# A change to a kernel

A Trainium2 kernel in Tile. Each change is traced through the code before it is run; then its result is given, and at the end why.

## The reference

~~~python
import numpy as np
import jax
import jax.numpy as jnp
def _softmax(x, axis=-1):
    return jax.nn.softmax(x, axis=axis)
def _gelu(x):
    return jax.nn.gelu(x, approximate=True)
def _silu(x):
    return jax.nn.silu(x)
def _sigmoid(x):
    return jax.nn.sigmoid(x)
def _layernorm(x, axis=-1, eps=1e-5):
    m = jnp.mean(x, axis=axis, keepdims=True)
    v = jnp.var(x, axis=axis, keepdims=True)
    return (x - m) / jnp.sqrt(v + eps)
def _scatter_add(tgt, idx, src, axis=0):
    return tgt.at[idx].add(src)
def _segment_sum(src, seg, n):
    return jax.ops.segment_sum(src, seg, n)
kernel_name = 'mk_conv_preact_d2_conv_nchw384_d61436'
def setup_inputs(seed: int = 0):
    np.random.seed(seed)
    _w = jnp.asarray
    def _rec_inputs():
        import jax
        import jax.numpy as jnp
        _gk = jax.random.key(seed)
        x = -0.0003483 + 1 * jax.random.normal(jax.random.fold_in(_gk, 1), (1, 384, 192, 192), jnp.float32)
        return x
    x = _rec_inputs()
    def _L0_conv_setup():
        import jax, jax.numpy as jnp
        import numpy as np
        from jax import lax
        DIM = 384
        HEADS = 8
        DS = 2
        def _topk_softmax(attn, kk):
            idx = lax.top_k(attn, kk)[1]
            mask = jax.nn.one_hot(idx, attn.shape[-1], dtype=attn.dtype).sum(-2)
            return jax.nn.softmax(jnp.where(mask > 0, attn, -jnp.inf), axis=-1)
        key = jax.random.key(seed)
        ks = jax.random.split(key, 6)
        d = DIM
        x = jax.random.normal(ks[0], (1, d, 192, 192), jnp.float32)
        w_qkv = jax.random.normal(ks[1], (3 * d, d), jnp.float32) * 0.02
        b_qkv = jnp.zeros((3 * d,), jnp.float32)
        w_dw = jax.random.normal(ks[2], (3 * d, 1, 3, 3), jnp.float32) * 0.1
        b_dw = jnp.zeros((3 * d,), jnp.float32)
        w_proj = jax.random.normal(ks[3], (d, d), jnp.float32) * 0.02
        b_proj = jnp.zeros((d,), jnp.float32)
        temperature = jnp.ones((HEADS, 1, 1), jnp.float32)
        a1 = jnp.array([0.2], jnp.float32)
        a2 = jnp.array([0.2], jnp.float32)
        a3 = jnp.array([0.2], jnp.float32)
        a4 = jnp.array([0.2], jnp.float32)
        return {'x': x, 'w_qkv': w_qkv, 'b_qkv': b_qkv, 'w_dw': w_dw, 'b_dw': b_dw, 'w_proj': w_proj, 'b_proj': b_proj, 'temperature': temperature, 'a1': a1, 'a2': a2, 'a3': a3, 'a4': a4}
    _L0_conv_all = _L0_conv_setup()
    _L0_conv_in = {k: v for k, v in _L0_conv_all.items() if k in ('w_qkv', 'b_qkv', 'w_dw', 'b_dw', 'w_proj', 'b_proj', 'temperature', 'a1', 'a2', 'a3', 'a4', )}
    del _L0_conv_all
    def _L1_conv_setup():
        import jax, jax.numpy as jnp
        import numpy as np
        STRIDE = 1
        PAD = 3
        def _dwconv(x, w, stride, pad):
            C = x.shape[1]
            return jax.lax.conv_general_dilated(x, w, window_strides=(stride, stride), padding=[(pad, pad), (pad, pad)], dimension_numbers=('NCHW', 'OIHW', 'NCHW'), feature_group_count=C)
        key = jax.random.key(seed)
        k1, k2 = jax.random.split(key)
        x = jax.random.normal(k1, (16, 384, 64, 64), dtype=jnp.float32)
        k_sz = 7
        fan_out = 1 * k_sz * k_sz
        std = np.sqrt(2.0 / fan_out).astype(np.float32)
        weight = jax.random.normal(k2, (384, 1, k_sz, k_sz), dtype=jnp.float32) * std
        return {'x': x, 'weight': weight}
    _L1_conv_all = _L1_conv_setup()
    _L1_conv_in = {k: v for k, v in _L1_conv_all.items() if k in ('weight', )}
    del _L1_conv_all
    return {
        "x": x,
        "L0_conv_w_qkv": _L0_conv_in["w_qkv"],
        "L0_conv_b_qkv": _L0_conv_in["b_qkv"],
        "L0_conv_w_dw": _L0_conv_in["w_dw"],
        "L0_conv_b_dw": _L0_conv_in["b_dw"],
        "L0_conv_w_proj": _L0_conv_in["w_proj"],
        "L0_conv_b_proj": _L0_conv_in["b_proj"],
        "L0_conv_temperature": _L0_conv_in["temperature"],
        "L0_conv_a1": _L0_conv_in["a1"],
        "L0_conv_a2": _L0_conv_in["a2"],
        "L0_conv_a3": _L0_conv_in["a3"],
        "L0_conv_a4": _L0_conv_in["a4"],
        "L1_conv_weight": _L1_conv_in["weight"],
    }
def reference(x, L0_conv_w_qkv, L0_conv_b_qkv, L0_conv_w_dw, L0_conv_b_dw, L0_conv_w_proj, L0_conv_b_proj, L0_conv_temperature, L0_conv_a1, L0_conv_a2, L0_conv_a3, L0_conv_a4, L1_conv_weight):
    import jax
    import jax.numpy as jnp
    def _L0_conv_ref(x, w_qkv, b_qkv, w_dw, b_dw, w_proj, b_proj, temperature, a1, a2, a3, a4):
        import jax, jax.numpy as jnp
        import numpy as np
        from jax import lax
        DIM = 384
        HEADS = 8
        DS = 2
        def _topk_softmax(attn, kk):
            idx = lax.top_k(attn, kk)[1]
            mask = jax.nn.one_hot(idx, attn.shape[-1], dtype=attn.dtype).sum(-2)
            return jax.nn.softmax(jnp.where(mask > 0, attn, -jnp.inf), axis=-1)
        b, c, h, w = x.shape
        qkv = jnp.einsum('bchw,oc->bohw', x, w_qkv) + b_qkv[None, :, None, None]
        hs, ws = (h // DS, w // DS)
        qkv = qkv.reshape(b, 3 * c, hs, DS, ws, DS).max(axis=(3, 5))
        qkv = lax.conv_general_dilated(qkv, w_dw, (1, 1), 'SAME', feature_group_count=3 * c, dimension_numbers=('NCHW', 'OIHW', 'NCHW'))
        qkv = qkv + b_dw[None, :, None, None]
        q, k, v = jnp.split(qkv, 3, axis=1)
        hw = hs * ws
        C = c // HEADS
        q = q.reshape(b, HEADS, C, hw)
        k = k.reshape(b, HEADS, C, hw)
        v = v.reshape(b, HEADS, C, hw)
        q = q / jnp.clip(jnp.linalg.norm(q, axis=-1, keepdims=True), 1e-12)
        k = k / jnp.clip(jnp.linalg.norm(k, axis=-1, keepdims=True), 1e-12)
        attn = jnp.einsum('bhcn,bhdn->bhcd', q, k) * temperature[None]
        out = _topk_softmax(attn, C // 2) @ v * a1 + _topk_softmax(attn, C * 2 // 3) @ v * a2 + _topk_softmax(attn, C * 3 // 4) @ v * a3 + _topk_softmax(attn, C * 4 // 5) @ v * a4
        out = out.reshape(b, c, hs, ws)
        out = jax.nn.gelu(out, approximate=False)
        out = jnp.repeat(jnp.repeat(out, DS, axis=2), DS, axis=3)
        out = jnp.einsum('bchw,oc->bohw', out, w_proj) + b_proj[None, :, None, None]
        return out
    def _L1_conv_ref(x, weight):
        import jax, jax.numpy as jnp
        import numpy as np
        STRIDE = 1
        PAD = 3
        def _dwconv(x, w, stride, pad):
            C = x.shape[1]
            return jax.lax.conv_general_dilated(x, w, window_strides=(stride, stride), padding=[(pad, pad), (pad, pad)], dimension_numbers=('NCHW', 'OIHW', 'NCHW'), feature_group_count=C)
        w_sym = (weight + jnp.rot90(weight, k=1, axes=(2, 3)) + jnp.rot90(weight, k=2, axes=(2, 3)) + jnp.rot90(weight, k=3, axes=(2, 3))) * 0.25
        return _dwconv(x, w_sym, STRIDE, PAD)
    def _gn(v, G=32, eps=1e-5):
        B_, C_, H_, W_ = v.shape
        g = v.reshape(B_, G, C_ // G, H_, W_)
        m = jnp.mean(g, axis=(2, 3, 4), keepdims=True)
        s = jnp.var(g, axis=(2, 3, 4), keepdims=True)
        return ((g - m) / jnp.sqrt(s + eps)).reshape(v.shape)
    def _ln_c(v, eps=1e-6):
        m = jnp.mean(v, axis=1, keepdims=True)
        s = jnp.var(v, axis=1, keepdims=True)
        return (v - m) / jnp.sqrt(s + eps)
    def _ln_t(v, eps=1e-5):
        m = jnp.mean(v, axis=-1, keepdims=True)
        s = jnp.var(v, axis=-1, keepdims=True)
        return (v - m) / jnp.sqrt(s + eps)
    def _to_tokens(v):
        B_, C_, H_, W_ = v.shape
        return v.reshape(B_, C_, H_ * W_).transpose(0, 2, 1)
    def _from_tokens(t, like):
        B_, C_, H_, W_ = like.shape
        return t.transpose(0, 2, 1).reshape(B_, C_, H_, W_)
    x = x + _L0_conv_ref(_gn(x), L0_conv_w_qkv, L0_conv_b_qkv, L0_conv_w_dw, L0_conv_b_dw, L0_conv_w_proj, L0_conv_b_proj, L0_conv_temperature, L0_conv_a1, L0_conv_a2, L0_conv_a3, L0_conv_a4)
    x = x + _L1_conv_ref(_gn(x), L1_conv_weight)
    return x
~~~

## The kernel

This version passes the check below. Parts that the changes do not touch are left out, as marked.

~~~python
from contextlib import ExitStack
import concourse.bass as bass
import concourse.tile as tile
from concourse import mybir
from concourse.masks import make_identity
from concourse._compat import with_exitstack
F32 = mybir.dt.float32
AF = mybir.ActivationFunctionType
ALU = mybir.AluOpType
AX = mybir.AxisListType
P = 128
C = 384
KT = C // P
O3 = 3 * C
CT = O3 // P
HW = 192
PS = HW // 2
HEADS = 8
HC = C // HEADS
KKS = (HC // 2, HC * 2 // 3, HC * 3 // 4, HC * 4 // 5)
GROUPS = 32
GC = C // GROUPS
PR = 4
NB = PS // PR
# ... lines 25 to 32 left out
MEET = [
    [
        dt
        for dt in range(KT)
        if any(
            (TURN + ct * P + j) % C // HC in range(dt * P // HC, ((dt + 1) * P - 1) // HC + 1)
# ... lines 39 to 49 left out
KS = 7
TR = 32
NT = HW // TR
ED = 8
# ... lines 54 to 77 stand in the diff
@with_exitstack
def conv_preact_d2(
    ctx: ExitStack,
    tc: tile.TileContext,
    x: bass.AP,
    wqkvT: bass.AP,
    bqkv: bass.AP,
    wdw: bass.AP,
    bdw: bass.AP,
    wprojT: bass.AP,
    bproj: bass.AP,
    temp: bass.AP,
    a1: bass.AP,
    a2: bass.AP,
    a3: bass.AP,
    a4: bass.AP,
    w7: bass.AP,
    out: bass.AP,
):
    nc = tc.nc
    PSUM = bass.MemoryType.PSUM
    xv = x.rearrange("(t p) n -> p t n", p=P)
    const = ctx.enter_context(tc.tile_pool(name="const", bufs=1))
# ... lines 101 to 106 stand in the diff
    nc.vector.memset(ones, 1.0)
    halfneg = const.tile([P, KT], F32, name="halfneg")
    nc.vector.memset(halfneg, -0.5)
    halfpos = const.tile([P, 2 * KT], F32, name="halfpos")
    nc.vector.memset(halfpos, 0.5)
    gsel = const.tile([P, KT, C], F32, name="gsel")
    nc.gpsimd.memset(gsel, 1.0)
    for kt in range(KT):
        g = gsel[:, kt, :].rearrange("p (g j) -> p g j", j=GC)
        nc.gpsimd.affine_select(
            out=g, in_=g, compare_op=ALU.is_ge, fill=0.0, base=kt * P,
            pattern=[[-GC, GROUPS], [0, GC]], channel_multiplier=1,
        )
        nc.gpsimd.affine_select(
            out=g, in_=g, compare_op=ALU.is_ge, fill=0.0, base=GC - 1 - kt * P,
            pattern=[[GC, GROUPS], [0, GC]], channel_multiplier=-1,
        )
    hsel = const.tile([HEADS, C], F32, name="hsel")
    nc.gpsimd.memset(hsel, 1.0)
    hv = hsel.rearrange("p (g j) -> p g j", j=HC)
    nc.gpsimd.affine_select(
        out=hv, in_=hv, compare_op=ALU.is_equal, fill=0.0, base=0,
# ... lines 129 to 151 left out
    w7s = const.tile([P, KT, KS, KS], F32, name="w7s")
# ... lines 153 to 175 left out
        for kt in range(KT):
# ... lines 177 to 192 left out
    def along_free(dst, src, pool, name, tag=None, pin=lambda ins: ins):
# ... lines 194 to 204 left out
    ROW = (NT + 2) * (PS + 2)
    def row_tiles(pool, name, n):
        t = pool.tile([P, n * KT * ROW], F32, name=name)
        rows = [
# ... lines 209 to 212 left out
    vrows, rowbuf = row_tiles(rowp, "rows", 3)
# ... lines 214 to 243 left out
    spots = [rowbuf[:, k * 512 : (k + 1) * 512] for k in range(3 * KT * ROW // 512)]
# ... lines 245 to 252 left out
    keep = tc.keep_in_program_order
    with tc.tile_pool(name="stp", bufs=1) as stp, tc.tile_pool(name="xsp", bufs=5) as xsp:
# ... lines 255 to 314 left out
        mids = stp.tile([P, KT + 1], F32, name="mids0")
# ... lines 316 to 353 left out
        for kt in range(TWO):
            normed(kt, total(f"gs0_{kt}", 2, terms[kt]), mids[:, kt : kt + 1])
        for kt in range(TWO):
# ... lines 357 to 359 left out
        for lo, hi in ((0, 2 * C), (2 * C, O3)):
            for kt in range(TWO):
                nc.scalar.mul(wq[:, kt, lo:hi], wq[:, kt, lo:hi], rstd0[:, kt : kt + 1])
        def begin(i):
            b, ct, g = begun_qk[i]
            ps = next(large)
            rows = held[b].rearrange("p t (r c) -> p t r c", c=HW)
# ... lines 367 to 380 left out
        kt = TWO
        mid = mids[:, kt : kt + 1]
# ... lines 383 to 404 left out
        stats0, settled = normed(kt, ps, mid)
# ... lines 406 to 426 left out
    with tc.issue_after(loaded):
        whole = (C - TURN) // P
# ... lines 429 to 431 left out
        over = C - TURN - whole * P
        nc.sync.dma_start(wp[0:over, whole], wprojT[C - over :])
        nc.sync.dma_start(wp[over:P, whole], wprojT[0:TURN])
    sumd = const.tile([P, CT], F32, name="sumd")
    with tc.issue_after(settled):
        nc.vector.tensor_reduce(sumd, wd, AX.X, ALU.add)
    negb = const.tile([P, CT], F32, name="negb")
    bdb = const.tile([P, CT], F32, name="bdb")
    def fill(dst, ct, *shape):
# ... lines 441 to 443 left out
        src = ones[:, 0:n]
        if len(shape) == 2:
            src = src.rearrange("p (a b) -> p a b", b=shape[1])
        nc.scalar.mul(dst, src, negb[:, ct : ct + 1])
    def row_borders(tiles):
        for ct, t in enumerate(tiles):
# ... lines 450 to 456 stand in the diff
    def image_rows(ct, b, t0, nt):
        return bass.AP(
            x.tensor,
            x.offset + (ct * P * HW + t0 * TR + b * RB) * HW,
            [[HW * HW, P], [TR * HW, nt], [1, RB * HW]],
        )
    def convolve(i, t0, ct, xb, pin):
        b, rows = order[i], place(i)
        o = (2 * KT + ct) * P
        ps = pv.tile([P, UT, 512], F32, name=f"pv{b}_{t0}_{ct}", tag="pv")
        for u in range(UT):
            for kt in range(KT):
                pin(
                    nc.tensor.matmul(
                        ps[:, u, 0 : RB * HW], wq[:, kt, o : o + P], xb[:, u, kt, :],
# ... lines 472 to 474 left out
        pin(
            nc.vector.tensor_reduce(
                rows[ct][:, 1 + t0 : 1 + t0 + UT, 1 : PS + 1],
                ps[:, :, 0 : RB * HW].rearrange("p u (a w b) -> p u w a b", a=2, b=2),
                AX.XY,
# ... lines 480 to 483 left out
    def depthwise_v(i, ct, dys, pin=lambda ins: ins):
        b = order[i % NBC]
        if (i, ct) not in vbs:
            tag = f"vlast{i}" if i >= NBC - 1 else "vb"
            vbs[i, ct] = vp.tile(
                [P, NT, PS], F32, name=f"vb{i}_{ct}", tag=tag, bufs=KT if i >= NBC - 1 else 2 * KT
            )
        dst = vbs[i, ct]
        for dy in dys:
            r = b + dy - 1
            t0 = 1 + r // NBC
            rows = place(i + dy - 1)[ct]
            for j in range(3):
                src = rows[:, t0 : t0 + NT, j : j + PS]
                w = wd[:, 2 * KT + ct, 3 * dy + j : 3 * dy + j + 1]
                if (i, ct) in begun:
                    pin(nc.vector.scalar_tensor_tensor(dst, src, w, dst, ALU.mult, ALU.add))
                else:
                    begun.add((i, ct))
                    pin(
                        nc.vector.tensor_scalar(
                            dst, src, w, bdb[:, 2 * KT + ct : 2 * KT + ct + 1], ALU.mult, ALU.add
                        )
                    )
    with ExitStack() as bx:
        padp = bx.enter_context(tc.tile_pool(name="padp", bufs=1))
        qkp = bx.enter_context(tc.tile_pool(name="qkp", bufs=5))
# ... lines 511 to 516 stand in the diff
                keep(
                    nc.gpsimd.tensor_copy(
                        bass.AP(
                            g.tensor,
                            g.offset + (GP + ED - 1) * ED,
                            [g.ap[0], [ED, KS], [GP * ED, KS], [GP * ED + 1, ED]],
                        ),
                        w7s[:, kt].unsqueeze(3).to_broadcast([P, KS, KS, ED]),
# ... lines 525 to 527 left out
                cs = slice(kt * P, (kt + 1) * P)
                for i in range(1, WIN - 1):
                    f = row_of(i)
                    for k in range(2):
                        keep(nc.gpsimd.dma_start(
                            wt[k, f : f + ED, cs].rearrange("f c n -> c f n"),
                            bass.AP(
                                g.tensor,
                                g.offset + (k * GP * ED + i - 1) * ED,
                                [g.ap[0], [GP * ED, ED], [1, ED * ED]],
                            ),
                        ))
                    if i % 2 == 0:
                        yield
# ... lines 542 to 549 stand in the diff
                        )
        rings = [
# ... lines 552 to 555 left out
        def pinned(ins):
            keep(ins)
            while ins.ins.engine == mybir.EngineType.PE and between and next(between[0], between) is between:
                between.pop(0)
            return ins
        def pooled(b, ct, xb, taps):
            rows = xb.rearrange("p t (r c) -> p t r c", c=HW)
            t = ring[ct]
            r0 = 1 + b % 3 * PR
            for g in range(3):
                begun, there = sums_qk.pop((b, ct, g), (None, False))
                ps = begun
                if not there:
                    ps = next(large)
                    if begun is not None:
                        nc.scalar.copy(ps, begun)
# ... lines 572 to 601 left out
        def bordered(b, ct):
            t = ring[ct]
            row = slice(1, PS + 1)
# ... lines 605 to 610 left out
        def depthwise(b, ct, dst, pin):
            r0 = b % 3 * PR
            acc = sum_bank(b)[:, 0:C].rearrange("p (r c) -> p r c", c=PS)
            for tap in range(9):
                i, j = divmod(tap, 3)
                src = ring[ct][:, r0 + i : r0 + i + PR, j : j + PS]
# ... lines 617 to 692 left out
        def transposed(b, ct, dst):
# ... lines 694 to 700 left out
            flat = dst.rearrange("p h w -> p (h w)")
# ... lines 702 to 706 left out
            waiting.append(squared(b, ct, flat))
# ... lines 708 to 714 left out
        def unit(b, ct, tap):
# ... lines 716 to 718 left out
            dst = begun_dw[b, ct]
            flat = dst.rearrange("p h w -> p (h w)")
            r0 = b % 3 * PR
            i, j = divmod(tap, 3)
            src = ring[ct][:, r0 + i : r0 + i + PR, j : j + PS]
# ... lines 724 to 730 left out
            else:
                part = parts[turn_of_part % len(parts)]
# ... lines 733 to 749 left out
        def summed_up():
            for b in range(1, NB):
                for ct in (1, 2, 3, 5):
                    dst = begun_dw.pop((b, ct))
                    r0 = b % 3 * PR
                    acc = sum_bank(b)[:, 0:C].rearrange("p (r c) -> p r c", c=PS)
                    before = dst
                    for tap in range(AHEAD_TAPS[ct], 9):
                        i, j = divmod(tap, 3)
                        src = ring[ct][:, r0 + i : r0 + i + PR, j : j + PS]
# ... lines 760 to 791 left out
        flat = more.rearrange("p k n -> p (k n)")
# ... lines 793 to 857 left out
        for b in range(2):
            xb = held.pop(b)
            for ct in range(2 * KT):
                dst, taps = None, iter(())
                if b > 0:
                    dst = qkp.tile([P, PR, PS], F32, name=f"qk{b}_{ct}", tag="qk")
# ... lines 864 to 890 left out
        def share(n):
            b, pair, half = groups[n]
            product(bank_of(n), combos[:, pair, 0], mixes[half][:, 2], True)
            keep(nc.scalar.copy(shared5[n % 2], bank_of(n)[:, 0:HN]))
        def base(n):
            b, pair, half = groups[n]
            product(bank_of(n), wq_of(0, 2 * pair), block_of(xbs[b], 0, 0, half), True)
            keep(nc.scalar.copy((bank_b0, bank_b1)[n % 2][:, 0:HN], bank_of(n)[:, 0:HN]))
        def second(n):
            b, pair, half = groups[n]
# ... lines 901 to 918 left out
        for n, (b, pair, half) in enumerate(groups):
# ... lines 920 to 982 left out
            r0 = 1 + b % 3 * PR
            wide = added.rearrange("p k (h w e) -> p k h w e", w=PS // 2, e=2)
# ... lines 985 to 996 left out
        later = [u for s in range(3) for u in units_of(NB, s)]
# ... lines 998 to 1042 left out
    def attention(ap):
# ... lines 1044 to 1049 left out
        for i, (mt, r0, r1, h) in enumerate(PIECES):
# ... lines 1051 to 1059 left out
        after = ap.tile([P, HH], F32, name="after")
# ... lines 1061 to 1071 left out
        before, behind = [ap.tile([P, KT, HC], F32, name=n) for n in ("before", "behind")]
# ... lines 1073 to 1098 left out
        top = ap.tile([P, KT], F32, name="top")
# ... lines 1100 to 1118 left out
        for i, kk in enumerate(KKS):
# ... lines 1120 to 1125 left out
        flat = em.rearrange("p i t c -> p (i t) c")
# ... lines 1127 to 1136 left out
        for i, (mt, r0, r1, h) in enumerate(PIECES):
# ... lines 1138 to 1140 left out
        for dt in range(KT):
            lo, hi = dt * P // HC * HC, ((dt + 1) * P - 1) // HC * HC + HC
# ... lines 1143 to 1165 left out
        for kt in range(KT):
# ... lines 1167 to 1196 left out
    ysum = const.tile([P, KT, NBC, 2], F32, name="ysum")
    sqsum = const.tile([P, KT, NBC, 2], F32, name="sqsum")
    mid1 = const.tile([P, KT], F32, name="mid1")
    negmid = const.tile([P, KT], F32, name="negmid")
    gp = dx.enter_context(tc.tile_pool(name="gp", bufs=1))
    yp = dx.enter_context(tc.tile_pool(name="yp", bufs=3))
# ... lines 1203 to 1209 stand in the diff
    def attend(i, pin=lambda ins: ins):
        b = order[i % NBC]
        vb = [vbs.pop((i, ct)).rearrange("p t c -> p (t c)") for ct in range(KT)]
        gl = gp.tile([P, KT, PBC], F32, name=f"gl{b}", tag="gl")
        for h in range(2):
            for ct in range(KT):
                dts = MEET[ct]
                ps = ptr.tile([P, C], F32, name=f"po{b}_{ct}_{h}", tag="tr")
# ... lines 1218 to 1228 left out
    sdv = sd.rearrange("(r p) c n -> r c p n", p=ED)
    def dve_keep(ins):
        return keep(ins) if ins.ins.engine == mybir.EngineType.DVE else ins
# ... lines 1232 to 1253 left out
    def load_r(i, ot):
        if i == NBC - 1:
            return xvs[:, :, ot]
        xr = xp2.tile([P, NT, RB * HW], F32, name=f"xr{order[i % NBC]}_{ot}", tag="xr")
        nc.sync.dma_start(xr, image_rows(ot, order[i % NBC], 0, NT))
        return xr
    def residual(i, ot, y, xr, pin):
        b = order[i % NBC]
        flat = sxs[(i * KT + ot) % len(sxs)]
        xq = xr.rearrange("p t (a j e) -> p a t j e", a=RB, e=ED)
        for a in range(RB):
            for e in (1, 0):
# ... lines 1266 to 1272 stand in the diff
                        y,
                        ALU.add,
                    )
# ... lines 1276 to 1281 left out
            nc.vector.tensor_tensor(m, m, chmean[:, ot : ot + 1], ALU.add)
            nc.vector.tensor_scalar_mul(negmid[:, ot : ot + 1], m, -1.0)
        for a in range(RB):
# ... lines 1285 to 1291 stand in the diff
                )
            )
            if a == 0:
# ... lines 1295 to 1310 stand in the diff
    spare = [(NBC, ct, dy) for ct in range(KT) for dy in (1, 2)]
    spare += [(NBC - 1, ct, 2) for ct in range(KT)]
    spare += [()] * (NBC - AHEAD - 1 - len(spare)) + [(NBC - 1, 0, 0)]
    for i in range(AHEAD, NBC):
# ... lines 1315 to 1345 left out
    for j, dys in ((NBC - 2, (2,)), (NBC - 1, (0, 1))):
        for ct in range(KT):
            depthwise_v(j, ct, dys[1:] if (j, ct) == (NBC - 1, 0) else dys, keep)
    before = [()] * KT
    for j in range(NBC - 2, NBC + 1):
        gl = attend(j, keep)
        after = []
        for ot in range(KT):
# ... lines 1354 to 1359 left out
            if (j, ot) == (NBC - 2, 1):
                for ct in range(KT):
                    depthwise_v(NBC, ct, (0,), keep)
        before = after
# ... lines 1364 to 1367 left out
    psx.close()
    with ExitStack() as ex_:
        fixed = ex_.enter_context(tc.tile_pool(name="fixed", bufs=1))
# ... lines 1371 to 1394 stand in the diff
        def queue(n):
            engine = nc.sync if n < 2 else nc.scalar
            return lambda dst, src: keep(engine.dma_start(dst, src))
        def load_w(n):
            w = wbufs[n % len(wbufs)]
            queue(n)(
                w.rearrange("p b c n -> p b (c n)"), wt[:, :, span(n)].rearrange("b k c n -> k b (c n)")
            )
# ... lines 1403 to 1419 stand in the diff
            mains[n] = load_main(n)
        mv1 = const.tile([P, KT, 2], F32, name="mv1")
        yt = const.tile([P, KT], F32, name="yt")
        nc.vector.tensor_reduce(yt, ysum.rearrange("p t b h -> p t (b h)"), AX.X, ALU.add)
        nc.vector.scalar_tensor_tensor(
            mv1[:, :, 0], yt, 1.0 / (PS * PS), chmean, ALU.mult, ALU.add
        )
        nc.vector.tensor_reduce(mv1[:, :, 1], sqsum.rearrange("p t b h -> p t (b h)"), AX.X, ALU.add)
        nc.vector.tensor_tensor(yt, mv1[:, :, 0], mid1, ALU.subtract)
        nc.vector.tensor_tensor(yt, yt, yt, ALU.mult)
        nc.vector.scalar_tensor_tensor(
            mv1[:, :, 1], mv1[:, :, 1], 1.0 / (HW * HW), yt, ALU.mult, ALU.subtract
        )
        mean1 = const.tile([P, KT], F32, name="mean1")
        rstd1 = const.tile([P, KT], F32, name="rstd1")
        def busy(ps, n):
            for _ in range(n):
                keep(nc.tensor.matmul(ps[:, 0:H], wp[:, 0, 0:P], wp[:, 1, 0:H], start=True, stop=True))
        with tc.tile_pool(name="gps1", bufs=1, space=PSUM) as gps:
            ps = over_groups(gps, mid1.unsqueeze(2), 1, "gs_mid1")
            gmid = const.tile([P, KT], F32, name="gmid")
            nc.vector.tensor_scalar_mul(gmid, ps[:, :, 0], 1.0 / GC)
            busy(gps.tile([P, 512], F32, name="busy"), 16)
            ps = over_groups(gps, about(mv1, gmid, "1"), 2, "gs1")
            norm_of(ps, gmid, mean1, rstd1, "1")
# ... lines 1445 to 1466 stand in the diff
            keep(nc.vector.tensor_scalar_mul(dg, ident, src[:, kt : kt + 1]))
            return dg
        def along(dst, src, kt):
            ps = pc.tile([P, 2, 512], F32, name=f"al{kt}", tag="pc")
# ... lines 1471 to 1494 stand in the diff
        off1 = const.tile([P, KT], F32, name="off1")
# ... lines 1496 to 1554 stand in the diff
        def swapped(n, apart):
            res = outp.tile([P, NT, RQ, HW], F32, name=f"res{n}", tag="res")
            for k in range(NT):
                keep(
                    nc.vector.transpose(
                        res[:, k].rearrange("p r (j q) -> p j r q", q=ED)[:, :, ::-1],
# ... lines 1561 to 1573 stand in the diff
            if n + 2 < steps:
# ... lines 1575 to 1582 stand in the diff
            for q in range(CB // 2):
                ps = pc.tile([P, 2, 512], F32, name=f"pc{n}_{q}", tag="pc")
# ... lines 1585 to 1597 stand in the diff
                c = n * CB + 2 * q
                o = n % 2 * CB + 2 * q
                src = ps[:, :, 0 : 2 * NT * NJ].rearrange("p k (t n) -> p k t n", t=NT)
                dst = apart[:, :, o : o + 2].rearrange("p t k n -> p k t n")
                if q == 3:
                    keep(nc.vector.tensor_scalar_mul(dst, src, rb[:, c : c + 1]))
                else:
# ... lines 1605 to 1622 stand in the diff
                swapping = swapped(n // 2, apart)
        for _ in swapping:
            pass
# ... lines 1626 to 1675 left out
~~~

## The check

Each version is built for the chip and then run in the instruction-level simulator with its race detector on. The run must end, and the outputs must be finite and agree with the reference within bounds. A version can fail by a data race, a semaphore race, a deadlock, NaN or inf, wrong values, a read of memory that it has not written, or a refusal by the build. The simulator fills memory that was never written with NaN and refuses most reads of bytes that still belong to an earlier tile. Tile gives a tile its slot at its first write; tiles of one tag take their slots in the order in which the code first writes them, while other ready work may be reordered; a deadlock over slots is found when the kernel is built.

## Change 1, to the kernel above

~~~diff
--- before.py
+++ after.py
@@ -54,24 +54,25 @@
 NJ = HW // ED
 JP = NJ + 1
 STRIPS = NT * JP
-PLACES = {1: 0, 2: STRIPS, 3: 2 * STRIPS, 0: 3 * STRIPS, 4: 3 * STRIPS + JP}
-SLOTS = 4 * NT + 1
-FIRST_ROW, LAST_ROW = 3 * NT, 4 * NT
+PITCH = 160
+PLACES = {1: 0, 2: PITCH, 3: 2 * PITCH, 0: 3 * PITCH, 4: 3 * PITCH + JP}
+RUN = 3 * PITCH + STRIPS + JP + 1
+FIRST, LAST = PLACES[0], PLACES[0] + STRIPS
 TURNS = ((1, 2), (3, 0))
-RUN = SLOTS * JP
 HALO = KS // 2
 Q = 32
 RQ = Q // ED
 WIN = 2 * ED
 GP = 3 * ED - 3
 ONE = (WIN - 1) * ED
+ROWS = 6
 def row_of(i):
-    return (0, 2, 1, 3)[i // RQ] * Q + i % RQ * ED
+    return (1, 2, 0, 3)[i // RQ] * Q + i % RQ * ED
 RB = 2
 NBC = TR // RB
 PBC = NT * PS
 UT = 2
-FIRST = NBC - 3
+AT_FIRST = NBC - 3
 CB = 8
 CO = 16
 Z = 512
@@ -101,6 +102,7 @@
     dram = ctx.enter_context(tc.tile_pool(name="dram", bufs=1, space=bass.MemoryType.DRAM))
     sd = dram.tile([ED * ED, C, RUN], F32, name="sd")
     wt = dram.tile([2, P, C, ED * ED], F32, name="wt")
+    marks = dram.tile([ROWS, RUN], F32, name="marks")
     ident = const.tile([P, P], F32, name="ident")
     make_identity(nc, ident)
     ones = const.tile([P, P], F32, name="ones")
@@ -450,7 +452,7 @@
             fill(t[:, :, 0 : PS + 2 : PS + 1], 2 * KT + ct, NT + 2, 2)
             fill(t[:, 0, :], 2 * KT + ct, PS + 2)
             fill(t[:, NT + 1, :], 2 * KT + ct, PS + 2)
-    order = [(FIRST + i) % NBC for i in range(NBC)]
+    order = [(AT_FIRST + i) % NBC for i in range(NBC)]
     def place(i):
         i %= NBC
         return vrows[i] if i < 2 else vrows[2 + (i - 2) % 3]
@@ -511,6 +513,28 @@
         trp = bx.enter_context(tc.tile_pool(name="trp", bufs=1))
         gwp = bx.enter_context(tc.tile_pool(name="gwp", bufs=1))
         def weights():
+            top, bottom = FIRST, PLACES[3] + STRIPS - JP
+            for f0, f1 in ((0, 4), (4, ROWS)):
+                g = gwp.tile([P, WIN, GP, ED], F32, name=f"marks{f0}", tag="g")
+                line = g.rearrange("p w g e -> p (w g e)")[0:1]
+                keep(nc.gpsimd.memset(line, 0.0))
+                for f in range(f0, f1):
+                    row = line[:, (f - f0) * RUN : (f - f0 + 1) * RUN]
+                    if f == 0:
+                        spots = [row]
+                    elif f == 1:
+                        spots = [
+                            row[:, PLACES[u] + j : PLACES[u] + j + STRIPS - JP * (u > 0) + 1 : JP]
+                            for u in range(4) for j in (0, JP - 1)
+                        ]
+                    else:
+                        at = (top, bottom)[f % 2]
+                        spots = [row[:, at : at + JP : JP - 1 if f > 3 else 1]]
+                    for spot in spots:
+                        keep(nc.gpsimd.memset(spot, 1.0))
+                keep(nc.gpsimd.dma_start(
+                    marks[f0:f1], line[:, 0 : (f1 - f0) * RUN].rearrange("p (f n) -> p f n", n=RUN)
+                ))
             for kt in range(KT):
                 g = gwp.tile([P, WIN, GP, ED], F32, name=f"g{kt}", tag="g")
                 keep(nc.gpsimd.memset(g, 0.0))
@@ -542,8 +566,14 @@
         with tc.issue_after(loaded):
             for kt in range(KT):
                 cs = slice(kt * P, (kt + 1) * P)
+                for r0, at, m in ((0, FIRST, JP), (RQ, LAST, JP + 1)):
+                    for r in range(r0, r0 + RQ, 2):
+                        nc.sync.dma_start(
+                            sd[r * ED : (r + 2) * ED, cs, at : at + m].rearrange("f c n -> c f n"),
+                            z[:, 0 : 2 * ED * m].rearrange("p (f n) -> p f n", n=m),
+                        )
                 for b in range(2):
-                    for f in (0, ONE):
+                    for f in (row_of(0), ONE):
                         nc.sync.dma_start(
                             wt[b, f : f + ED, cs].rearrange("f c n -> c f n"),
                             z.rearrange("p (f n) -> p f n", f=ED),
@@ -1203,7 +1233,7 @@
     sxp = dx.enter_context(tc.tile_pool(name="sxp", bufs=1))
     sxs = []
     for i in range(3):
-        t = sxp.tile([P, JP + RB * ED * STRIPS + JP], F32, name=f"sx{i}")
+        t = sxp.tile([P, 1 + RB * ED * STRIPS + PITCH - STRIPS], F32, name=f"sx{i}")
         nc.gpsimd.memset(t, 0.0)
         sxs.append(t)
     junk = wq[:, 0:2, 0 : ED // 2 * NT * NJ].rearrange("p k (n j) -> p k n j", j=NJ)
@@ -1266,7 +1296,7 @@
                 pin(
                     nc.vector.tensor_tensor(
                         bass.AP(
-                            flat.tensor, flat.offset + JP + (a * ED + e) * STRIPS,
+                            flat.tensor, flat.offset + 1 + (a * ED + e) * STRIPS,
                             [flat.ap[0], [JP, NT], [1, NJ], [2 * STRIPS, ED // 2]],
                         ),
                         xq[:, a, :, :, e:ED:2],
@@ -1285,7 +1315,7 @@
             pin(
                 nc.scalar.activation(
                     junk,
-                    flat[:, JP + a * ED * STRIPS : JP + (a + 1) * ED * STRIPS].rearrange(
+                    flat[:, 1 + a * ED * STRIPS : 1 + (a + 1) * ED * STRIPS].rearrange(
                         "p (k n j) -> p k n j", k=2, j=JP
                     )[:, :, :, 0:NJ],
                     AF.Square, bias=negmid[:, ot : ot + 1], accum_out=sqsum[:, ot, b, a : a + 1],
@@ -1295,16 +1325,15 @@
                 yield
         cs = slice(ot * P, (ot + 1) * P)
         u, r = divmod(b * RB + RQ, ED)
-        lead = JP * (u == 4)
-        o = PLACES[u] - lead
-        n = STRIPS + JP * (u % 4 == 0)
+        o, n = PLACES[u], STRIPS + u // 4 if u % 4 == 0 else PITCH
+        engine = nc.gpsimd if i < NBC else nc.sync
         for a in range(RB):
             for e in (0, RQ):
-                nc.gpsimd.dma_start(
+                engine.dma_start(
                     sdv[r + a, cs, RQ - e : ED - e, o : o + n],
                     bass.AP(
                         flat.tensor,
-                        flat.offset + JP + (a * ED + e) * STRIPS - (e > 0) - lead,
+                        flat.offset + 1 + (a * ED + e) * STRIPS - (e > 0),
                         [flat.ap[0], [STRIPS, RQ], [1, n]],
                     ),
                 )
@@ -1371,24 +1400,67 @@
         wbufs = [fixed.tile([P, 2, CB, ED * ED], F32, name=f"w_{i}") for i in range(3)]
         wide = ex_.enter_context(tc.tile_pool(name="wide", bufs=1))
         eye = wide.tile([P, 2, ED, RQ], F32, name="eye")
-        mask = wide.tile([P, 2], F32, name="mask")
-        mb, sb, rb = [wide.tile([P, C], F32, name=name) for name in ("mb", "sb", "rb")]
-        mm = wide.tile([P, C, 2], F32, name="mm")
-        offs = wide.tile([P, KT, ED * ED], F32, name="offs")
+        mids = wide.tile([P, GROUPS, 2, ED * RQ], F32, name="mids")
+        sb, rb = [wide.tile([P, C], F32, name=name) for name in ("sb", "rb")]
+        edges = wide.tile([P, KT, 2, ROWS, ED * ED], F32, name="edges")
         datap = ex_.enter_context(tc.tile_pool(name="datap", bufs=1))
-        mainbufs = [datap.tile([P, CB, SLOTS, JP], F32, name=f"main{i}") for i in range(3)]
+        mainbufs = [datap.tile([P, CB, RUN], F32, name=f"main{i}") for i in range(3)]
         outp = ex_.enter_context(tc.tile_pool(name="outp", bufs=2))
         for k in range(2):
             for h in range(2):
                 nc.gpsimd.tensor_copy(
                     eye[:, k, h * RQ : (h + 1) * RQ],
-                    ident[:, (1 + h) * Q : (2 + h) * Q].rearrange("k (r p) -> k r p", p=ED)[
+                    ident[:, 2 * h * Q : (2 * h + 1) * Q].rearrange("k (r p) -> k r p", p=ED)[
                         :, ::-1, (1 - k) * RQ : (2 - k) * RQ
                     ],
                 )
-        for k in range(2):
-            hits = ident.rearrange("k (r p) -> k r p", p=ED)[:, :, k * RQ : (k + 1) * RQ]
-            nc.vector.tensor_reduce(mask[:, k : k + 1], hits, AX.XY, ALU.add)
+        ge = nc.gpsimd
+        few = HALO * HALO
+        table = wide.tile([P, KT, HALO + 2 * few], F32, name="table")
+        sums_of, firsts_of, lasts_of = [
+            table[:, :, a : a + n] for a, n in ((0, HALO), (HALO, few), (HALO + few, few))
+        ]
+        cumul = wide.tile([P, KT, HALO, KS], F32, name="cumul")
+        with tc.issue_after(settled):
+            ge.tensor_copy(cumul[:, :, 0], w7s[:, :, 0])
+            for k in range(1, HALO):
+                ge.tensor_tensor(cumul[:, :, k], cumul[:, :, k - 1], w7s[:, :, k], ALU.add)
+            for name, at in ((firsts_of, lambda m: m), (lasts_of, lambda m: KS - 1 - m)):
+                grid = name.rearrange("p t (k m) -> p t k m", m=HALO)
+                ge.tensor_copy(grid[:, :, :, 0], cumul[:, :, :, at(0)])
+                for m in range(1, HALO):
+                    ge.tensor_tensor(
+                        grid[:, :, :, m], grid[:, :, :, m - 1], cumul[:, :, :, at(m)], ALU.add
+                    )
+            ge.tensor_copy(sums_of, cumul[:, :, :, 0])
+            for m in range(1, KS):
+                ge.tensor_tensor(sums_of, sums_of, cumul[:, :, :, m], ALU.add)
+            ge.memset(edges, 0.0)
+        grid = edges.rearrange("p t b f (r q) -> p t b f r q", q=ED)
+        low, high = slice(0, HALO), slice(ED - HALO, ED)
+        def place_edge(dst, src):
+            for kt in range(KT):
+                ge.tensor_copy(dst[:, kt], src[:, kt])
+        def lined(b, f, r, q, dim, back):
+            src = sums_of[:, :, ::-1] if back else sums_of
+            place_edge(grid[:, :, b, f, r, q], src.unsqueeze(dim).to_broadcast(
+                [P, KT, HALO, ED] if dim == 3 else [P, KT, ED, HALO]
+            ))
+        every = slice(0, ED)
+        lined(0, 1, every, low, 2, True)
+        lined(1, 1, every, high, 2, False)
+        lined(0, 2, high, every, 3, False)
+        lined(0, 3, low, every, 3, True)
+        corner = {}
+        for name, t in (("f", firsts_of), ("l", lasts_of)):
+            corner[name] = t.rearrange("p t (k m) -> p t k m", m=HALO)
+        place_edge(grid[:, :, 0, 4, high, low], corner["f"][:, :, :, ::-1])
+        place_edge(grid[:, :, 1, 4, high, high], corner["l"])
+        place_edge(grid[:, :, 0, 5, low, low], corner["l"][:, :, ::-1, ::-1])
+        place_edge(grid[:, :, 1, 5, low, high], corner["f"][:, :, ::-1])
+        for b in range(2):
+            for f in (4, 5):
+                ge.tensor_scalar_mul(edges[:, :, b, f], edges[:, :, b, f], -1.0)
         steps = C // CB
         def span(n):
             return slice(n * CB, (n + 1) * CB)
@@ -1403,17 +1475,12 @@
             return w
         def load_main(n):
             main = mainbufs[n % len(mainbufs)]
-            for k in range(2):
-                queue(n)(
-                    main[2 * k * Q : (2 * k + 1) * Q].rearrange("p c t j -> p c (t j)"),
-                    sd[k * Q : (k + 1) * Q, span(n)],
-                )
+            queue(n)(main[Q : 3 * Q], sd[:, span(n)])
             return main
         ws, mains = {0: load_w(0)}, {}
         for main in mainbufs:
             nc.sync.dma_start(
-                main[ONE : ONE + 1].rearrange("p c t j -> p (c t j)"),
-                ones[0 : CB * 5, 0 : RUN // 5],
+                main[ONE : ONE + ROWS], marks.unsqueeze(1).to_broadcast([ROWS, CB, RUN])
             )
         for n in range(2):
             ws[n] = ws[n] if n == 0 else load_w(n)
@@ -1445,22 +1512,35 @@
         std1 = const.tile([P, KT], F32, name="std1")
         def tiled(kt):
             return slice(kt * P, (kt + 1) * P)
-        def middle(n):
+        half = (ED + 1) * RQ
+        def middle(n, add):
+            centre = ws[n].rearrange("p b c n -> p b (c n)")
             for i in range(0, CB, 4):
-                c = n * CB + i
-                for k in range(2):
-                    mid = ws[n][0 : 3 * Q, k, i : i + 4].rearrange(
-                        "p c (r q) -> p (c r) q", q=ED
-                    )[:, :, k * RQ : (k + 1) * RQ]
-                    keep(
-                        nc.vector.scalar_tensor_tensor(
-                            mid,
-                            eye[0 : 3 * Q, k].rearrange("p r q -> p (r q)").unsqueeze(1).to_broadcast(
-                                [3 * Q, 4, ED * RQ]
-                            ),
-                            sb[0 : 3 * Q, c : c + 1], mid, ALU.mult, ALU.add,
-                        )
-                    )
+                g = (n * CB + i) // GC
+                mid = bass.AP(
+                    ws[n].tensor, ws[n].offset + i * ED * ED,
+                    [[ws[n].ap[0][0], 3 * Q], [CB * ED * ED + RQ, 2], [ED, 4 * ED], [1, RQ]],
+                )
+                keep(
+                    add(
+                        mid, mid,
+                        mids[0 : 3 * Q, g].unsqueeze(2).to_broadcast([3 * Q, 2, 4, ED * RQ]),
+                        ALU.add,
+                    )
+                )
+        def middles(kt):
+            lo, hi = [-(-k * P // GC) for k in (kt, kt + 1)]
+            n = hi - lo
+            keep(
+                nc.vector.tensor_tensor(
+                    mids[:, lo:hi].rearrange("p g b n -> p g (b n)"),
+                    eye.rearrange("p b r q -> p (b r q)").unsqueeze(1).to_broadcast(
+                        [P, n, 2 * ED * RQ]
+                    ),
+                    sb[:, lo * GC : hi * GC : GC].unsqueeze(2).to_broadcast([P, n, 2 * ED * RQ]),
+                    ALU.mult,
+                )
+            )
         pc = ex_.enter_context(tc.tile_pool(name="pc", bufs=4, space=PSUM))
         def diagonal(src, kt):
             dg = wide.tile([P, P], F32, name=f"al_dg{kt}", tag="al_dg", bufs=3)
@@ -1471,24 +1551,13 @@
             dg = diagonal(src, kt)
             keep(nc.tensor.matmul(ps[:, 0, 0:P], ones, dg, start=True, stop=True))
             return lambda: keep(nc.vector.tensor_copy(dst[:, tiled(kt)], ps[:, 0, 0:P]))
-        def masked(kt):
-            keep(
-                nc.vector.tensor_tensor(
-                    mm[:, tiled(kt), :],
-                    mb[:, tiled(kt)].unsqueeze(2).to_broadcast([P, P, 2]),
-                    mask.unsqueeze(1).to_broadcast([P, P, 2]),
-                    ALU.mult,
-                )
-            )
         idle = pc.tile([P, 2, 512], F32, name="idle", tag="pc")
         busy(idle[:, 0], 2)
-        along(mb, mean1, 0)()
-        busy(idle[:, 0], 2)
-        masked(0)
         nc.vector.reciprocal(std1, rstd1)
         along(sb, std1, 0)()
-        busy(idle[:, 0], 3)
-        middle(0)
+        busy(idle[:, 0], 5)
+        middles(0)
+        middle(0, nc.vector.tensor_tensor)
         sumw = const.tile([P, KT], F32, name="sumw")
         with tc.issue_after(settled):
             nc.vector.tensor_reduce(sumw, w7s.rearrange("p t a b -> p t (a b)"), AX.X, ALU.add)
@@ -1496,59 +1565,60 @@
         nc.vector.tensor_tensor(sumw, sumw, mean1, ALU.mult)
         nc.vector.tensor_tensor(off1, mean0, std1, ALU.mult)
         nc.vector.tensor_tensor(off1, off1, sumw, ALU.subtract)
-        nc.vector.tensor_scalar_mul(offs[:, 0, :], ones[:, 0 : ED * ED], off1[:, 0:1])
+        def edged(kt):
+            keep(
+                nc.vector.tensor_scalar_mul(
+                    edges[:, kt].rearrange("p b f n -> p (b f n)"),
+                    edges[:, kt].rearrange("p b f n -> p (b f n)"), mean1[:, kt : kt + 1],
+                )
+            )
+            keep(
+                nc.vector.tensor_scalar_mul(
+                    edges[:, kt, 0, 0], ones[:, 0 : ED * ED], off1[:, kt : kt + 1]
+                )
+            )
+            for b in range(2):
+                keep(
+                    (nc.sync, nc.scalar)[b].dma_start(
+                        wt[b, ONE : ONE + ROWS, tiled(kt)].rearrange("f c n -> c f n"),
+                        edges[:, kt, b],
+                    )
+                )
+        edged(0)
         for n in ws:
             nc.sync.dma_start(
-                ws[n][ONE : ONE + 1, 0], offs[span(n), 0, :]
+                ws[n][ONE : ONE + ROWS].rearrange("p b c n -> p b (c n)"),
+                wt[:, ONE : ONE + ROWS, span(n)].rearrange("b k c n -> k b (c n)"),
             )
         along(rb, rstd1, 0)()
         for kt in range(1, KT):
-            nc.vector.tensor_scalar_mul(offs[:, kt, :], ones[:, 0 : ED * ED], off1[:, kt : kt + 1])
-        nc.sync.dma_start(wt[0, ONE].rearrange("(t p) n -> p t n", p=P), offs)
-        def borders(n, engines):
-            main, cs = mains[n], span(n)
-            for engine, base, slot in zip(engines, (0, 2 * Q), (FIRST_ROW, LAST_ROW)):
-                ends = main[base : base + Q, :, :, 0 : JP : JP - 1]
-                keep(
-                    engine.tensor_tensor(
-                        ends, ends,
-                        mm[base : base + Q, cs].unsqueeze(2).to_broadcast([Q, CB, SLOTS, 2]),
-                        ALU.add,
-                    )
-                )
-                keep(
-                    engine.tensor_copy(
-                        main[base : base + Q, :, slot],
-                        mb[base : base + Q, cs].unsqueeze(2).to_broadcast([Q, CB, JP]),
-                    )
-                )
+            edged(kt)
         def below(n, copy, base, rows, cs=slice(0, CB)):
             main = mains[n]
-            to = main[base + Q : base + Q + rows, cs].rearrange("p c t j -> p c (t j)")
-            src = main[base : base + rows, cs].rearrange("p c t j -> p c (t j)")
-            keep(copy(to[:, :, 0 : 2 * STRIPS], src[:, :, STRIPS : 3 * STRIPS]))
-            dims = list(src.ap)
+            to, src = main[base[0] : base[0] + rows, cs], main[base[1] : base[1] + rows, cs]
+            keep(copy(to[:, :, 0 : 2 * PITCH], src[:, :, PITCH : 3 * PITCH]))
+            turns = to[:, :, 2 * PITCH : 4 * PITCH].rearrange("p c (k n) -> p c k n", k=2)
             keep(
                 copy(
-                    to[:, :, 2 * STRIPS : 4 * STRIPS].rearrange("p c (k n) -> p c k n", k=2),
+                    turns[:, :, :, 0:STRIPS],
                     bass.AP(
                         src.tensor, src.offset + PLACES[4],
-                        [dims[0], dims[1], [-PLACES[4], 2], [1, STRIPS]],
+                        [src.ap[0], src.ap[1], [-PLACES[4], 2], [1, STRIPS]],
                     ),
                 )
             )
-        def stored(n, res, k):
-            for quad in range(P // Q):
+        def stored(n, res, part):
+            for quad in part:
                 h, g = divmod(quad, 2)
-                for kk in range(3 * k, 3 * k + 3):
-                    row = TURNS[h][k] * ED + (1 - g) * RQ + 2 * (kk % 3) * TR
+                for k in range(2):
+                    row = TURNS[h][k] * ED + (1 - g) * RQ
                     keep(
                         nc.sync.dma_start(
                             bass.AP(
                                 out.tensor, out.offset + (n * CO * HW + row) * HW,
-                                [[HW * HW, CO], [TR * HW, 2], [1, RQ * HW]],
+                                [[HW * HW, CO], [TR * HW, NT], [1, RQ * HW]],
                             ),
-                            res[quad * Q : (quad + 1) * Q, kk].rearrange("p r n -> p (r n)"),
+                            res[quad * Q + k : (quad + 1) * Q : 2].rearrange("p t r n -> p t (r n)"),
                         )
                     )
         columns = 2 * NJ
@@ -1561,13 +1631,12 @@
                         apart[:, k].rearrange("p c (s j) -> p j (c s)", j=NJ),
                     )
                 )
-                if k % 3 == 2:
-                    stored(n, res, k // 3)
                 yield
-        borders(0, (nc.gpsimd, nc.vector))
+            stored(n, res, (0, 2, 1, 3))
+        LOWER = ((0, Q), Q), ((3 * Q, 2 * Q), KS * ED - Q)
         for cs in (slice(0, 2), slice(2, CB)):
-            below(0, nc.gpsimd.tensor_copy, 0, Q, cs)
-            below(0, nc.scalar.copy, 2 * Q, KS * ED - Q, cs)
+            below(0, nc.gpsimd.tensor_copy, *LOWER[0], cs)
+            below(0, nc.scalar.copy, *LOWER[1], cs)
         swapping = iter(())
         later = {2 * kt: kt for kt in range(1, KT)}
         for n in range(steps):
@@ -1575,8 +1644,8 @@
                 ws[n + 2] = load_w(n + 2)
                 mains[n + 2] = load_main(n + 2)
             if n + 1 < steps:
-                borders(n + 1, (nc.gpsimd, nc.gpsimd))
-                below(n + 1, nc.gpsimd.tensor_copy, 0, Q)
+                middle(n + 1, nc.gpsimd.tensor_tensor)
+                below(n + 1, nc.gpsimd.tensor_copy, *LOWER[0])
             w, main = ws.pop(n), mains.pop(n)
             if n % 2 == 0:
                 apart = outp.tile([P, NT, CO, columns], F32, name=f"apart{n}", tag="apart")
@@ -1585,13 +1654,15 @@
                 for k in range(2):
                     i = 2 * q + k
                     for j in range(2):
-                        rows = ONE + 1 - j
                         for h in range(2):
                             keep(
                                 nc.tensor.matmul(
                                     ps[h * 2 * Q : (h + 1) * 2 * Q, k, 0 : 2 * NT * NJ],
-                                    w[0:rows, j, i],
-                                    main[0:rows, i, 2 * NT * h : 2 * NT * (h + 1), j : j + NJ],
+                                    w[0 : ONE + ROWS, j, i],
+                                    bass.AP(
+                                        main.tensor, main.offset + i * RUN + 2 * h * PITCH + j,
+                                        [[main.ap[0][0], ONE + ROWS], [JP, NT], [PITCH, 2], [1, NJ]],
+                                    ),
                                     start=(j == 0), stop=(j == 1), skip_group_check=True,
                                 )
                             )
@@ -1605,18 +1676,17 @@
                     keep(nc.scalar.mul(dst, src, rb[:, c : c + 1]))
                 next(swapping, None)
                 if q == 0 and n + 1 < steps:
-                    middle(n + 1)
-                    below(n + 1, nc.scalar.copy, 2 * Q, KS * ED - Q)
+                    below(n + 1, nc.scalar.copy, *LOWER[1])
                 if q == 1 and n in later:
-                    dgs = [diagonal(v, later[n]) for v in (mean1, std1, rstd1)]
+                    dgs = [diagonal(v, later[n]) for v in (std1, rstd1)]
             if n in later:
                 ps = pc.tile([P, 2, 512], F32, name=f"al{later[n]}", tag="pc")
                 for i, dg in enumerate(dgs):
                     cs = slice(i * P, (i + 1) * P)
                     keep(nc.tensor.matmul(ps[:, 0, cs], ones, dg, start=True, stop=True))
-                for i, d in enumerate((mb, sb, rb)):
+                for i, d in enumerate((sb, rb)):
                     keep(nc.vector.tensor_copy(d[:, tiled(later[n])], ps[:, 0, i * P : (i + 1) * P]))
-                masked(later[n])
+                middles(later[n])
             if n % 2:
                 for _ in swapping:
                     pass
~~~

### Trace

1. Hunks in order.
   - Constants: PITCH=160, PLACES={1:0, 2:160, 3:320, 0:480, 4:505}, RUN=656, FIRST=480, LAST=630, ROWS=6, a new `row_of`; the old FIRST becomes `AT_FIRST`.
   - New DRAM tile `marks` [6,656].
   - `weights()` builds `marks` through tag "g".
   - Zero DMAs into `sd`; zero rows of `wt` move to `row_of(0)` and ONE.
   - `sx` tiles, their offsets, the `sd` stores and the last store's queue.
   - Tail pools: `mids`, `edges`, `table`, `cumul` come; `mask`, `mb`, `mm`, `offs` go. `eye` columns change.
   - `load_main` is one DMA; `marks` go to partitions 120..125.
   - `middle`/`middles`, `edged`, `below`, `stored`, matmul operands; `borders` and `masked` removed.

2. Marks. Tile "g" has 16*21*8=2688 elements on partition 0; four rows take 2624 and two take 1312. Row 1, u=0: 480..630 and 504..654 by 25, seven each; u=1: 0..125 and 24..149, six each. All lie inside 656. A memset of the whole line precedes the spots, so every DRAM mark is written. The source is [1,f,656] and the destination [f,656]; the old line `ones[0 : CB * 5, 0 : RUN // 5]` into a one-partition row also differed in shape. `spots` is local to `weights`, so the outer list is safe.

3. Is every byte of `sd` written before `queue(n)(main[Q : 3 * Q], sd[:, span(n)])` reads it? Units 1..3 write 160 each: 0..479 for all r. Unit 0 exists for b=0,1, r=4..7: 480..629; the zero DMA at LAST with m=26 covers 630..655 for those rows. Unit 4 is b=14,15, r=0..3: 505 plus 151 reaches 655; zeros at FIRST cover 480..504. `z` must hold 2*8*26=416 columns; its `f=ED` view into 64-wide rows makes it 512. Full cover.

4. Do the longer stores leave `flat`? The tile is 1+2400+10=2411 wide. Worst: a=1, e=4, last phase 15: start 1+15*150-1=2250, plus 160 ends at 2410. Inside. For e=4 index 0 reads the preceding block's pad (t=5, j=24), zero from the memset, since adds write only [JP,NT],[1,NJ]. Index 24 for e=0 is also a zero pad. Tails 150..159 carry the next phase's data; whether anything reads them is step 6.

5. Partition order. `row_of`: i 0..3 gives 32..63, 4..7 gives 64..95, 8..11 gives 0..31, 12..14 gives 96..119. `load_main` puts r=0..3 at 32 and r=4..7 at 64. `LOWER` copies 32..63 to 0..31 and 64..87 to 96..119, the next unit's rows 0..3 and 4..6. Row i=0 sits at 32..39, exactly where `for f in (row_of(0), ONE)` zeroes the weights. With marks at 120..125, all 126 rows of K have an author, and start partitions are 0, 32, 64, 96.

6. `below`: positions 0..319 take 160..479, so unit 1 gets 2 and unit 2 gets 3. Position 320 takes 505..654 (unit 4) and 480 takes 0..149 (unit 1). The gaps 470..479 and 630..655 of the lower partitions stay unwritten. The matmul reads 320h + 25t + 160k + j + c; the largest offset within a unit is 125+1+23=149. The matmul reads no gap, tail or position 655.

7. Output order. The rhs runs t, k, column: 6*2*24=288, within one bank of 512. `apart[:, t]` is then 48 = (unit of pair, 24); the transpose gives partition 2c+s. `res[quad * Q + k : (quad + 1) * Q : 2]` takes 16 channels of unit `TURNS[h][k]`, with strips stepping TR*HW. h=0 reads 0,160 as units 1,2; h=1 reads 320,480 as 3,0. The step of two partitions is in dim 0, the dimension from which the Trainium skill's DMA page says partitions are taken. `stored` runs when the generator finishes, by the seventh `next` or the draining loop.

8. Does zero halo plus edge rows equal the old mean halo? Needed: + mean1 times the weights that fall outside. Output row index is reversed (`::-1`), so top is `high`; q is not. Left, b=0: mark at column 0 meets c=0; q=0 needs three columns, sums[2], and `back=True` gives that. Right, b=1: mark at 24 meets c=23; q=5 needs one, forward. Top mark 480..504 is unit 0, strip 0; index 5 is row 2, sums[0], forward. Bottom mark 445..469 is unit 3, strip 5; index 0 is row 7, sums[2], reversed. Using row sums for columns and bottoms rests on the rotation symmetry of `w_sym`; the lines that fill `w7s` are left out.

9. Corners, row 4: 480 for b=0, 504 for b=1, top-left rows 0..k by columns 0..m, m reversed; top-right `lasts_of`. Row 5: bottom-left equals `lasts_of` under a half turn, both reversed; bottom-right `firsts_of`, k reversed. The factor -1 removes the double count. `edged` multiplies by mean1, the very value the old halo held, then overwrites [0,0] with off1; [1,0] stays 0. Signs agree.

10. Who writes ws rows 120..125? `load_w` for n=0,1 may fetch zeros, then the DMA after `edged(0)` refetches `wt[:, 120:126]`; channels 0..15 lie in kt=0. Later loads come after `edged(1)`, `edged(2)` in code, and Tile orders tile accesses. In `cumul`, `table`, `edges` each read follows a full write or memset.

11. `middle`: steps 516, 8, 1 reach b=0 q 0..3 and b=1 q 4..7, as before. The group index holds because blocks of 4 never cross 12. `middles`: kt 0 fills groups 0..10, 1 fills 11..21, 2 fills 22..31, sampling channels 0..120, 132..252, 264..372. Group 11 is first needed at n=16; it is filled after n=2. `eye` takes ident columns 0..31 and 64..95, matching rows 8..11 and 4..7. Shapes [96,2,32,4] against [96,2,4,32] have the same flat order; the old line combined [96,32,4] with [96,4,32]. Three free dims, both inputs in quadrant 0: legal.

12. Buffers. `main` (n+2)%3 was last read in trip n-1, tracked by Tile. Tag "pc" keeps four slots, with one fewer use; `al_dg` takes two of three. Space: new tail tiles add 2976+8192+9216+504 less 5384, about 15.5 KB. Visible tail tiles sum to about 172 KB; other tiles of the live `const` pool are in lines left out, so a total cannot be formed. `mids` is rebound only after its printed earlier uses.

13. Weighing. The riskiest new access is the matmul's read across pitched units; offset 149 against STRIPS=150 closes it. Values hold through steps 8 and 9. What remains open is space and the mismatched view in `tensor_tensor`; neither shows a fault. The forecast is a pass.

Verdict before the run: it passes the check (chance of passing: 82 in 100).

### Result

The version passed the check.

## Why change 1 passed

A near version produced NaN or inf:

~~~text
NonfiniteError: wt_61 has 8192 nan elements, 6.25%
~~~

From that version to this one:

~~~diff
--- before.py
+++ after.py
@@ -567,12 +567,12 @@
             for kt in range(KT):
                 cs = slice(kt * P, (kt + 1) * P)
-                for r0, at in ((0, FIRST), (RQ, LAST)):
+                for r0, at, m in ((0, FIRST, JP), (RQ, LAST, JP + 1)):
                     for r in range(r0, r0 + RQ, 2):
                         nc.sync.dma_start(
-                            sd[r * ED : (r + 2) * ED, cs, at : at + JP].rearrange("f c n -> c f n"),
-                            z[:, 0 : 2 * ED * JP].rearrange("p (f n) -> p f n", n=JP),
+                            sd[r * ED : (r + 2) * ED, cs, at : at + m].rearrange("f c n -> c f n"),
+                            z[:, 0 : 2 * ED * m].rearrange("p (f n) -> p f n", n=m),
                         )
                 for b in range(2):
-                    for f in (0, ONE):
+                    for f in (row_of(0), ONE):
                         nc.sync.dma_start(
                             wt[b, f : f + ED, cs].rearrange("f c n -> c f n"),
@@ -1326,5 +1326,5 @@
         cs = slice(ot * P, (ot + 1) * P)
         u, r = divmod(b * RB + RQ, ED)
-        o, n = PLACES[u], STRIPS if u % 4 == 0 else PITCH
+        o, n = PLACES[u], STRIPS + u // 4 if u % 4 == 0 else PITCH
         engine = nc.gpsimd if i < NBC else nc.sync
         for a in range(RB):
~~~

The riskiest point is the renumbered weight rows. `row_of` now begins with `(1, 2, 0, 3)`, so window row 0 moves from partition 0 to 32..39. The loop `for i in range(1, WIN - 1)` stores i = 1..14 only, at 40..63, 64..95, 0..31 and 96..119. Row 0 must therefore be zeroed by the other DMA, and `for f in (row_of(0), ONE)` does that at 32..39 (and 120..127).

The near version kept `for f in (0, ONE)`. Its zeros went to rows 0..7, which i = 8 fills anyway, and nothing wrote 32..39. `load_w` reads `wt[:, :, span(n)]`: 2 x 128 x 8 x 64 = 131072 elements. The unwritten part is 2 x 8 x 8 x 64 = 8192, or 6.25%, exactly the message. Before the change `row_of(0)` was 0, so the literal was right.

The other two edits close a second gap, which that run did not report: with `at + JP` the rows from RQ on would leave `sd` position 655 unwritten, though `load_main` reads it. The passing line uses `JP + 1`, reaching 655. For the rows below RQ the second hunk does the same: with `STRIPS` alone unit 4 would end at 654, and `STRIPS + u // 4` stores 151 columns from 505.

The rule, that memory never written is NaN, comes from the stated check; the message shows it applied to a DMA's DRAM source.

On a chip. No chip run of this version is shown, and a pass in the simulator leaves that open.

The trace in hindsight. The forecast was right. Step 5 decided it: it set i = 0 at 32..39, "exactly where `for f in (row_of(0), ONE)` zeroes the weights", which is the line the near version lacked. Step 3 closed the other gap by finding zeros at 630..655 for the upper rows and unit 4's store reaching 655 for the lower ones. The pass settles the open doubts on space (step 12, whose total rested on left-out tiles) and on the `mid` view whose shape differs from the `mids` operand (step 11). Step 8 assumed the rotation symmetry, because the lines filling `w7s` are left out; the agreement with the reference supports it. Step 13 named the matmul's offset 149 as riskiest, while the near run failed on the weight rows.

To carry over. When a row map such as `row_of` is permuted, list the rows its loop skips and check that the separate zero fill names them through the map, not by an old literal, before a whole-tensor load reads them.
